# A change to a kernel

A Trainium2 kernel in raw Bass. Each change is traced through the code before it is run; then its result is given, and at the end why.

## The inputs

From the reference program:

~~~python
kernel_name = 'mk_adj_preln_d4_adj_r2_318d94'
~~~

The reference program's inputs, by name, type and shape:

~~~text
x: float32 [2048, 128]
adj: float32 [2048, 2048]
L1_gnn_W: float32 [128, 256]
L1_gnn_b: float32 [128]
L2_gnn_conv_w: float32 [7, 128, 128]
L2_gnn_conv_b: float32 [7, 128]
L2_gnn_pool_w: float32 [3, 128]
L2_gnn_bn_g: float32 [7, 128]
L2_gnn_bn_b: float32 [7, 128]
L3_gnn_weight: float32 [256, 128]
~~~

## The kernel

This version passes the check below. Parts that the changes do not touch are left out, as marked.

~~~python
import concourse.bass as bass
from concourse import mybir
from contextlib import ExitStack
F32 = mybir.dt.float32
F16 = mybir.dt.float16
BF16 = mybir.dt.bfloat16
I32 = mybir.dt.int32
U32 = mybir.dt.uint32
ALU = mybir.AluOpType
ACT = mybir.ActivationFunctionType
AX = mybir.AxisListType
P = 128
N0 = 2048
NL = [N0 >> l for l in range(4)]
TL = [n // P for n in NL]
QL = [max(1, n // 512) for n in NL]
CW = [min(512, n) for n in NL]
S = 2048.0
SY = 16.0
LN_EPS = 1e-5
BN_EPS = 1e-5
CLAMP = 9.0109139
PAY = 132
GL = [0, 1, 2, 3, 2, 1, 0]
class Banks:
    def __init__(self, full, free):
        self.full, self.free = full, free
        self.count = [0] * 8
        self.at = {}
        self.turn = {"aux": 0}
    def plan(self, stage, n, banks=None):
        for i in range(n):
            b = banks[i % len(banks)] if banks else 4 + self.turn["aux"] % 4
            if not banks:
                self.turn["aux"] += 1
            self.at[(stage, i)] = (b, self.count[b])
            self.count[b] += 1
    def bank(self, stage, i=0):
        return self.at[(stage, i)][0]
    def wait_free(self, pe, stage, i=0):
        b, nth = self.at[(stage, i)]
        if nth:
            pe.wait_ge(self.free[b], nth)
    def filled(self, ins, stage, i=0):
        ins.then_inc(self.full[self.at[(stage, i)][0]], 1)
    def wait_full(self, eng, stage, i=0):
        b, nth = self.at[(stage, i)]
        eng.wait_ge(self.full[b], nth + 1)
    def read(self, ins, stage, i=0):
        ins.then_inc(self.free[self.at[(stage, i)][0]], 1)
    def wait_read(self, eng, stage, i=0):
        b, nth = self.at[(stage, i)]
        eng.wait_ge(self.free[b], nth + 1)
class Steps:
    def __init__(self, eng, sem):
        self.eng, self.sem, self.n = eng, sem, 0
    def did(self, ins):
        ins.then_inc(self.sem, 1)
        self.n += 1
    def settle(self):
        self.eng.wait_ge(self.sem, self.n)
def graph_stack_kernel(nc, x, adj, sage_w, sage_b, conv_w, conv_b, pool_w, bn_g, bn_b, cat_w, out, debug=None):
    ctx = ExitStack()
    with ctx:
        def sb(name, shape, dt=F32):
            return ctx.enter_context(nc.sbuf_tensor(name, shape, dt))
        sems = {}
        def sem(name):
            if name not in sems:
                sems[name] = ctx.enter_context(nc.semaphore(name))
            return sems[name]
        atp_dram = [nc.dram_tensor(f"adjT_part{j}", [N0, N0], F16).ap() for j in range(2)]
        a_dram = {l: nc.dram_tensor(f"a{l}_rows", [NL[l], NL[l]], F32).ap() for l in (1, 2)}
        at_dram = {l: nc.dram_tensor(f"a{l}T_rows", [NL[l], NL[l]], F32).ap() for l in (1, 2)}
        sorted_dram = [nc.dram_tensor(f"sorted{l}", [NL[l], PAY], F32).ap() for l in range(3)]
        up_dram = [nc.dram_tensor(f"up{l}", [NL[l], P], F32).ap() for l in range(3)]
        ps = ctx.enter_context(nc.psum_tensor("ps", [P, 8, 512], F32))
        big = sb("big", [P, 32768])
        mid = sb("mid", [P, 14336])
        def view(base, kb, shape, dt=F32):
            size = 1
            for n in shape:
                size *= n
            words = size * (4 if dt in (F32, I32, U32) else 2) // 4
            a = base[:, int(kb * 256):int(kb * 256) + words]
            if dt != F32:
                a = a.bitcast(dt)
            if len(shape) == 2:
                a = a.rearrange("p (a b) -> p a b", a=shape[0])
            return a
        at_hi = view(big, 0, [16, N0], F16)
        at_lo = view(big, 64, [16, N0], F16)
        atp = [at_hi, at_lo]
        h_nat = view(mid, 0, [16, P])
        zT0 = view(mid, 8, [N0])
        hT = view(mid, 16, [N0])
        xh = view(mid, 24, [16, P], F16)
        xl = view(mid, 28, [16, P], F16)
        aT = {1: view(mid, 0, [8, NL[1]]), 2: view(mid, 40, [4, NL[2]]), 3: view(mid, 48, [2, NL[3]])}
        junk = view(mid, 32, [N0], BF16)
        cmp0 = [view(mid, 32, [N0], BF16), view(mid, 36, [N0], BF16)]
        iota16 = view(mid, 32, [N0], F16)
        dblk = view(mid, 36, [2, P])
        vec_rows = view(mid, 37, [P])[0:24, :]
        zeros = view(mid, 37.5, [P])
        sageb = view(mid, 38, [P])[0:1, :]
        colacc = view(mid, 40, [N0])
        xs0 = view(mid, 40, [8, PAY])
        feat1 = view(mid, 44.25, [NL[1]])
        ties = view(mid, 48, [P])
        pool_b = view(mid, 48.5, [P])
        below = view(mid, 49, [P])
        sagew = view(mid, 54, [256])
        sagewT = view(mid, 55, [256])
        diag = view(mid, 54, [4, P])
        catw = view(mid, 54, [2, P])
        srow0 = view(mid, 16, [N0])
        pay0 = view(mid, 0, [16, PAY])
        res0 = sb("res0", [P, N0])
        x_nat = sb("x_nat", [P, 16, P])
        ring = [view(mid, 8, [N0]), view(mid, 16, [N0]), view(mid, 24, [N0]), res0[:, :]]
        res = {0: res0[:, :], 1: view(mid, 36, [NL[1]]), 2: view(mid, 50, [NL[2]])}
        dn_row = {0: view(mid, 40, [N0]), 1: view(mid, 32, [NL[1]]), 2: view(mid, 52, [NL[2]]),
                  3: view(big, 127, [NL[3]])}
        sel_l = [view(big, 32 * j, [16, 1024], F16) for j in range(2)]
        sel_b = [[view(big, 64 + 8 * s + 4 * j, [16, P], F16) for j in range(2)] for s in range(3)]
# ... lines 127 to 141 left out
        def lsel(l):
            return view(big, 64, [TL[l], NL[l + 1]]), view(big, 80, [TL[l], NL[l + 1]])
# ... lines 144 to 146 left out
        minus_s = sb("minus_s", [P, P], F16)
        ones = sb("ones", [P, P])
# ... lines 149 to 168 left out
        perm = [sb(f"perm{l}", [P, TL[l] // 2], I32) for l in range(3)]
        permf = sb("permf", [P, 8])
        full = [sem(f"bank{b}_full") for b in range(8)]
        free = [sem(f"bank{b}_free") for b in range(8)]
        bk = Banks(full, free)
        accs = [0, 1, 2, 3]
        bk.plan("setup", 1)
        bk.plan("pnorm", 1)
        bk.plan("msg", 4, accs)
        bk.plan("adjT", 64)
        bk.plan("csum", 1)
        bk.plan("msg_nat", 4)
        bk.plan("hT1", 4)
        bk.plan("prod1", 4, accs)
        bk.plan("out1", 4)
        bk.plan("dnrow0", 4)
        bk.plan("hT2", 4)
        def plan_gcn(g):
            q = QL[GL[g]]
            bk.plan(f"y{g}", q)
            bk.plan(f"conv{g}", q, accs)
        def plan_pool(l):
            bk.plan(f"score{l}", QL[l], accs)
            bk.plan(f"scol{l}", 1)
            bk.plan(f"pay{l}", QL[l])
            bk.plan(f"rank{l}", 1)
            bk.plan(f"xs{l}", QL[l + 1])
        plan_gcn(0)
# ... lines 197 to 219 left out
                for rt in range(TL[l + 1]):
                    bk.plan(f"selL{l}_{rt}", QL[l])
                    bk.plan(f"selB{l}_{rt}", QL[l])
                for c in range(TL[l + 1]):
                    bk.plan(f"sel{l}_{c}", 1, [c % 4])
        for g, l in ((3, 2), (4, 1), (5, 0)):
            bk.plan(f"upnat{l}", QL[l + 1])
            bk.plan(f"upin{l}", QL[l])
            if l == 0:
                bk.plan("dnrow0b", 4)
            plan_gcn(g + 1)
        bk.plan("unet_nat", 4)
        bk.plan("hT3", 4)
        bk.plan("prod3", 4, accs)
        bk.plan("out3", 4)
        levels, down, up, convs = range(4), (1, 2), (2, 1, 0), range(7)
        signals = {
            "ln_mv": [(s, 16) for s in range(4)], "ln_std": [(s, 4) for s in range(4)],
            "ln_r": [(s, 4) for s in range(4)], "ln_h": [(s, 16) for s in range(4)],
            "x_hi": [(s, 4) for s in (1, 3)], "x_lo": [(s, 4) for s in (1, 3)],
            "y_hi": [(g, 16) for g in (0, 6)], "z": [(g, QL[GL[g]]) for g in convs],
            "bn_mv": [(g, 1) for g in convs], "bn_std": [(g, 1) for g in convs],
            "bn_par": [(g, 1) for g in convs], "bn": [(g, QL[GL[g]]) for g in convs],
            "vals": [(l, 1) for l in levels], "pay_index": [(l, 1) for l in levels],
            "srow": [(l, 1) for l in levels], "pool_b": [(l, 1) for l in levels],
            "cmp": [(l, 3 * TL[l] - 2) for l in levels], "cmp_used": [(l, TL[l] - 1) for l in levels],
            "perm": [(l, 1) for l in levels], "deg": [(l, 2) for l in levels],
            "deg_root": [(l, 1) for l in levels], "dn": [(l, 1) for l in levels],
            "dn_blocks": [("dnrow0", 16), ("dnrow1", 8), ("dnrow2", 4), ("dnrow3", 2), ("dnrow0b", 16)],
            "unit": [(l, TL[l]) for l in (1, 2, 3)], "sorted": [(l, 16 * TL[l]) for l in levels],
            "xs_in": [(l, 16) for l in levels], "aT_out": [(l, 16 * TL[l]) for l in down],
# ... lines 251 to 255 left out
        def at(name, stage, n):
            before = 0
            for s, total in signals[name]:
                if s == stage:
                    return sem(name), before + n
                before += total
            raise KeyError((name, stage))
        def aux(stage, i=0):
            return ps[:, bk.bank(stage, i), :]
        def xin_of(g):
            return {0: hT, 1: feat1, 2: feat2, 3: feat3, 4: xin, 5: xin, 6: hT}[g]
        def z_of(g):
            return zT0 if GL[g] == 0 else zTs
        def bn_out(g):
            return {0: res[0], 1: res[1], 2: res[2], 3: zTs, 4: zTs, 5: zTs, 6: zT0}[g]
        def scratch(l):
            if l == 0:
                return srow0, cmp0, pay0, xs0
            return srow_s, cmp_s, pay_s, xs_s
        def blk(t):
            return slice((t % 4) * P, (t % 4 + 1) * P)
        def chunk_tiles(l, q):
            return range(4 * q, min(4 * q + 4, TL[l]))
        def ring_row_in(eng, it):
            eng.wait_ge(sem(f"row_in{it % 4}"), 16 * (it // 4 + 1))
        def sel_read(eng, l, c):
            if l == 1:
                bk.wait_read(eng, f"sel0_{c}_0")
                bk.wait_read(eng, f"sel0_{c}_1")
            else:
                bk.wait_read(eng, f"sel{l - 1}_{c}")
        def cmps(l, t):
            return 3 * (t + 1) - 1 - (1 if t == TL[l] - 1 else 0)
        block = ctx.enter_context(nc.Block())
        @block.sync
        def _(sp):
# ... lines 292 to 296 left out
            sp.dma_start(sagew, sage_w).then_inc(sem("vec_in"), 16)
            for it in range(16):
                if it >= 4:
                    sp.wait_ge(sem("row_used_pe"), it - 3)
                    if it % 2:
                        sp.wait_ge(sem("rows_dve"), (it - 4) // 2 + 1)
                    else:
                        sp.wait_ge(sem("rows_act"), (it - 4) // 2 + 1)
                    sp.wait_ge(sem("colacc"), it - 3)
                sp.dma_start(ring[it % 4], adj[it * P:(it + 1) * P, :]).then_inc(sem(f"row_in{it % 4}"), 16)
                if it == 3:
                    sp.dma_start(cw[:, :, :], conv_w.rearrange("g c o -> c g o")).then_inc(sem("w_in"), 16)
                    sp.dma_start(sageb, sage_b.rearrange("(a o) -> a o", a=1)).then_inc(sem("w_in"), 16)
            sp.wait_ge(sem("zeros"), 1)
            for l in range(3):
                for t in range(TL[l + 1], TL[l]):
                    sp.dma_start(up_dram[l][t * P:(t + 1) * P, :], zeros).then_inc(sem("zeros_out"), 16)
            sp.wait_ge(sem("at_hi"), 64)
            bk.wait_read(sp, "adjT", 60)
            bk.wait_read(sp, "adjT", 61)
            bk.wait_read(sp, "adjT", 62)
            bk.wait_read(sp, "adjT", 63)
            for j in range(2):
                for jt in range(0, 16, 4):
                    sp.dma_start(atp_dram[j][jt * P:(jt + 4) * P, :].rearrange("(t p) k -> p t k", p=P),
                                 atp[j][:, jt:jt + 4, :]).then_inc(sem("at_out"), 16)
            def sorted_in(l):
                sp.wait_ge(*at("sorted", l, 16 * TL[l]))
                sp.dma_start(scratch(l)[3][:, 0:TL[l + 1], :],
                             sorted_dram[l][0:NL[l + 1], :].rearrange("(t p) d -> p t d", p=P))\
                    .then_inc(sem("xs_in"), 16)
            def rows_out(l):
                for c in range(TL[l]):
                    sp.wait_ge(*at("unit", l, c + 1))
                    sel_read(sp, l, c)
                    sp.dma_start(at_dram[l][c * P:(c + 1) * P, :], aT[l][:, c, :]).then_inc(sem("aT_out"), 16)
                for rt in range(TL[l]):
                    for q in range(QL[l]):
                        bk.wait_read(sp, f"nat{l}_{rt}", q)
                    sp.dma_start(a_dram[l][rt * P:(rt + 1) * P, :], nst[rt % 2][:, 0:NL[l]])\
                        .then_inc(sem(f"a_out_{rt % 2}"), 16)
            def up_out(l):
                for q in range(QL[l + 1]):
                    bk.wait_read(sp, f"upnat{l}", q)
                sp.dma_start(up_dram[l][0:NL[l + 1], :].rearrange("(t p) d -> p t d", p=P),
                             upn[:, 0:TL[l + 1], :]).then_inc(sem("up_out"), 16)
# ... lines 343 to 361 left out
            for q in range(4):
                bk.wait_full(sp, "dnrow0b", q)
            sp.dma_start(catw, cat_w.rearrange("(a c) o -> c a o", a=2)).then_inc(sem("catw_in"), 16)
            for q in range(4):
                bk.wait_read(sp, "out3", q)
# ... lines 367 to 370 left out
        def _(pool):
            for tile in (ident[:, :], ident16[:, :], plus_s[:, :], minus_s[:, :], below):
                nc.gpsimd.memset(tile, 0.0).then_inc(sem("cleared"), 1)
            nc.gpsimd.memset(ones[:, :], 1.0).then_inc(sem("ones"), 1)
            nc.gpsimd.memset(ones_bf[:, :], 1.0).then_inc(sem("ones"), 1)
            pool.wait_ge(sem("cleared"), 5)
            for tile, fill, op in ((ident[:, :], 1.0, ALU.not_equal), (ident16[:, :], 1.0, ALU.not_equal),
# ... lines 378 to 382 left out
            nc.gpsimd.iota(index_col[:, :], pattern=[[P, 16]], base=0, channel_multiplier=1,
                           allow_small_or_imprecise_dtypes=True).then_inc(sem("index_col"), 1)
            nc.gpsimd.memset(zeros, 0.0).then_inc(sem("zeros"), 1)
            pool.wait_ge(sem("consts"), 5)
            for it in range(16):
# ... lines 388 to 393 left out
                if it:
                    pool.wait_ge(sem("colacc"), it)
                    nc.gpsimd.tensor_tensor(colacc, colacc, a, ALU.add).then_inc(sem("colacc"), 1)
                else:
                    nc.gpsimd.tensor_copy(colacc, a).then_inc(sem("colacc"), 1)
            def gather(dst, src, index, done):
                nc.gpsimd.indirect_dma_start(
                    out=dst, out_offset=None, in_=src,
                    in_offset=bass.IndirectOffsetOnAxis(index, 0)).then_inc(done, 16)
            def scatter(l):
                pool.wait_ge(*at("pay_index", l, 1))
                for q in range(QL[l]):
                    bk.wait_read(pool, f"pay{l}", q)
                bk.wait_read(pool, f"rank{l}")
                for t in range(TL[l]):
                    nc.gpsimd.indirect_dma_start(
                        out=sorted_dram[l],
                        out_offset=bass.IndirectOffsetOnAxis(rank[l][:, t:t + 1].bitcast(U32), 0),
                        in_=scratch(l)[2][:, t, :], in_offset=None).then_inc(sem("sorted"), 16)
            def unit_diag(l, c):
                sel_read(pool, l, c)
                b = aT[l][:, c, c * P:(c + 1) * P]
                nc.gpsimd.affine_select(out=b, in_=b, compare_op=ALU.not_equal, fill=1.0,
                                        base=0, pattern=[[-1, P]], channel_multiplier=1)\
                    .then_inc(sem("unit"), 1)
            scatter(0)
            nc.gpsimd.iota(iota16, pattern=[[1, N0]], base=0, channel_multiplier=0,
                           allow_small_or_imprecise_dtypes=True).then_inc(sem("iota16"), 1)
            pool.wait_ge(*at("perm", 0, 1))
            pool.wait_ge(sem("at_out"), 128)
            def p0(c):
                return perm[0][:, c:c + 1].bitcast(U32)
            def gather_l0(rt):
                if rt >= 3:
                    bk.wait_full(pool, f"selL0_{rt - 3}", 3)
                gather(g_ring[rt % 3], adj, p0(rt), sem(f"g_in{rt % 3}"))
            def gather_b0(c):
                if c >= 2:
                    bk.wait_full(pool, f"selB0_{c - 2}", 3)
                for j in range(2):
                    gather(b_ring[c % 2][j], atp_dram[j], p0(c), sem(f"b_in{c % 2}"))
# ... lines 435 to 468 left out
        def _(act):
            def copy_out(stage, i, dst, src, **kw):
                bk.wait_full(act, stage, i)
                bk.read(nc.scalar.activation(dst, src, ACT.Copy, **kw), stage, i)
            def layernorm(s, split):
                def std(c):
                    cs = slice(4 * c, 4 * c + 4)
                    act.wait_ge(*at("ln_mv", s, 4 * c + 4))
                    nc.scalar.activation(lnp[:, 0, cs], mv[:, cs, 1], ACT.Sqrt, bias=eps[:, 0:1])\
                        .then_inc(sem("ln_std"), 1)
                def rest(c):
                    act.wait_ge(*at("ln_r", s, c + 1))
                    for t in range(4 * c, 4 * c + 4):
                        nc.scalar.activation(h_nat[:, t, :], x_nat[:, t, :], ACT.Relu,
                                             bias=lnp[:, 2, t:t + 1], scale=lnp[:, 1, t:t + 1])\
                            .then_inc(sem("ln_h"), 1)
                    if split:
                        act.wait_ge(*at("ln_h", s, 4 * c + 4))
                        nc.scalar.activation(xh[:, 4 * c:4 * c + 4, :], h_nat[:, 4 * c:4 * c + 4, :],
                                             ACT.Copy, scale=S).then_inc(sem("x_hi"), 1)
                std(0)
                for c in range(1, 4):
                    std(c)
                    rest(c - 1)
                rest(3)
            bk.wait_full(act, "setup")
            nc.scalar.activation(sagewT, aux("setup")[:, 0:256], ACT.Copy).then_inc(sem("sagewT"), 1)
            bk.read(nc.scalar.activation(cols[:, :], aux("setup")[:, 256:280], ACT.Copy), "setup")
            bk.wait_full(act, "pnorm")
# ... lines 498 to 517 left out
            def hT_out(stage):
                for q in range(4):
                    copy_out(stage, q, hT[:, q * 512:(q + 1) * 512], aux(stage, q))
            def product_out(stage):
                for q in range(4):
                    copy_out(stage, q, zT0[:, q * 512:(q + 1) * 512], ps[:, q, :], scale=1.0 / (S * S))
            def degree_root(l):
                act.wait_ge(*at("deg", l, 2))
                nc.scalar.activation(degs[:, 1, 0:TL[l]], degs[:, 0, 0:TL[l]], ACT.Sqrt)\
                    .then_inc(sem("deg_root"), 1)
            def dn_row_out(l, stage):
                for q in range(QL[l]):
                    copy_out(stage, q, dn_row[l][:, q * CW[l]:(q + 1) * CW[l]], aux(stage, q)[:, 0:CW[l]],
                             scale=1.0 / (S * SY) if l == 0 else 1.0)
            def conv(g):
                l, w = GL[g], CW[GL[g]]
                act.wait_ge(*at("dn", l, 1))
                if l == 0:
                    act.wait_ge(sem("dny"), 1)
                for q in range(QL[l]):
                    bk.wait_full(act, f"y{g}", q)
                    ts = chunk_tiles(l, q)
                    for t in ts:
                        src = aux(f"y{g}", q)[:, blk(t)]
                        if l == 0:
                            nc.scalar.activation(xh[:, t, :], src, ACT.Copy, scale=dny[:, t:t + 1])\
                                .then_inc(sem("y_hi"), 1)
                        else:
                            ins = nc.scalar.activation(ys[:, t, :], src, ACT.Copy, scale=dn[l][:, t:t + 1])
                            if t == ts[-1]:
                                bk.read(ins, f"y{g}", q)
                for q in range(QL[l]):
                    bk.wait_read(act, f"conv{g}", q)
                    z = z_of(g)[:, q * w:(q + 1) * w]
                    nc.scalar.activation(z, z, ACT.Identity if g == 6 else ACT.Relu, bias=cols[:, g:g + 1])\
                        .then_inc(sem("z"), 1)
                act.wait_ge(*at("bn_mv", g, 1))
                nc.scalar.activation(bnp[:, 2:3], bnp[:, 1:2], ACT.Sqrt, bias=eps[:, 1:2])\
                    .then_inc(sem("bn_std"), 1)
                act.wait_ge(*at("bn_par", g, 1))
                for q in range(QL[l]):
                    sl = slice(q * w, (q + 1) * w)
                    nc.scalar.activation(bn_out(g)[:, sl], z_of(g)[:, sl], ACT.Identity,
                                         bias=bnp[:, 5:6], scale=bnp[:, 4:5]).then_inc(sem("bn"), 1)
            def pooling(l):
                bk.wait_read(act, f"scol{l}")
# ... lines 564 to 566 left out
                for q in range(QL[l]):
                    bk.wait_full(act, f"pay{l}", q)
                    ts = chunk_tiles(l, q)
                    for t in ts:
                        ins = nc.scalar.activation(pay[:, t, 0:P], aux(f"pay{l}", q)[:, blk(t)],
                                                   ACT.Copy, scale=vals[:, t:t + 1])
                        if t == ts[-1]:
                            bk.read(ins, f"pay{l}", q)
                act.wait_ge(sem("index_col"), 1)
                nc.scalar.activation(pay[:, 0:TL[l], P:PAY],
                                     index_col[:, 0:TL[l]].unsqueeze(2).to_broadcast([P, TL[l], PAY - P]), ACT.Copy)\
                    .then_inc(sem("pay_index"), 1)
            def kept_features(l):
                dst = {0: feat1, 1: feat2, 2: feat3}[l]
                for q in range(QL[l + 1]):
                    w = CW[l + 1]
                    copy_out(f"xs{l}", q, dst[:, q * w:(q + 1) * w], aux(f"xs{l}", q)[:, 0:w])
            def natural_rows(l):
                for rt in range(TL[l]):
                    if rt >= 2 and l < 3:
                        act.wait_ge(*at(f"a_out_{rt % 2}", l, 16 * (rt // 2)))
                    w = CW[l]
                    for q in range(QL[l]):
                        bk.wait_full(act, f"nat{l}_{rt}", q)
                        bk.read(nc.scalar.activation(nst[rt % 2][:, q * w:(q + 1) * w],
                                                     aux(f"nat{l}_{rt}", q)[:, 0:w], ACT.Copy,
                                                     accum_out=rsum[l][:, rt, q:q + 1]), f"nat{l}_{rt}", q)
            layernorm(1, True)
            hT_out("hT1")
            product_out("prod1")
            degree_root(0)
            dn_row_out(0, "dnrow0")
            layernorm(2, False)
            hT_out("hT2")
            conv(0)
            pooling(0)
            kept_features(0)
            def sel_l0(rt):
                for q in range(4):
                    bk.wait_full(act, f"selL0_{rt}", q)
                    nc.scalar.activation(sel_l[0][:, 4 * q:4 * q + 4, rt * P:(rt + 1) * P],
                                         aux(f"selL0_{rt}", q).rearrange("p (a b) -> p a b", a=4), ACT.Copy, scale=S)\
                        .then_inc(sem("sel_hi"), 1)
            def sel_b0(c):
                if c >= 3:
                    for half in range(2):
                        bk.wait_full(act, f"sel0_{c - 3}_{half}")
                for q in range(2):
                    copy_out(f"selB0_{c}", q, sel_b[c % 3][0][:, 8 * q:8 * q + 8, :].rearrange("p a b -> p (a b)"),
                             aux(f"selB0_{c}", q).bitcast(F16))
            def sel0_out(c):
                for half in range(2):
                    copy_out(f"sel0_{c}_{half}", 0, aT[1][:, c, half * 512:(half + 1) * 512],
                             ps[:, bk.bank(f"sel0_{c}_{half}"), :], scale=1.0 / (S * S))
# ... lines 621 to 631 left out
            def up_natural(l):
                for q in range(QL[l + 1]):
                    n = len(chunk_tiles(l + 1, q))
                    copy_out(f"upnat{l}", q, upn[:, 4 * q:4 * q + n, :].rearrange("p a b -> p (a b)"),
                             aux(f"upnat{l}", q)[:, 0:n * P])
# ... lines 637 to 660 left out
        def _(dve):
            own = Steps(dve, sem("dve_own"))
            V = nc.vector
            V.memset(eps[:, 0:1], LN_EPS).then_inc(sem("eps"), 1)
            V.memset(eps[:, 1:2], BN_EPS).then_inc(sem("eps"), 1)
            def layernorm(s, ready, split):
                def moments(c):
                    ready(c)
                    for t in range(4 * c, 4 * c + 4):
                        own.did(V.bn_stats(stats[:, t, :], x_nat[:, t, :]))
                    own.settle()
                    for t in range(4 * c, 4 * c + 4):
                        V.bn_aggr(mv[:, t, :], stats[:, t, :]).then_inc(sem("ln_mv"), 1)
                def rest(c):
                    cs = slice(4 * c, 4 * c + 4)
                    dve.wait_ge(*at("ln_std", s, c + 1))
                    own.did(V.reciprocal(lnp[:, 1, cs], lnp[:, 0, cs]))
                    own.settle()
                    V.scalar_tensor_tensor(lnp[:, 2, cs], mv[:, cs, 0], -1.0, lnp[:, 1, cs], ALU.mult, ALU.mult)\
                        .then_inc(sem("ln_r"), 1)
                def low(c):
                    cs = slice(4 * c, 4 * c + 4)
                    dve.wait_ge(*at("x_hi", s, c + 1))
                    V.scalar_tensor_tensor(xl[:, cs, :].rearrange("p a b -> p (a b)"),
                                           h_nat[:, cs, :].rearrange("p a b -> p (a b)"), S,
                                           xh[:, cs, :].rearrange("p a b -> p (a b)"), ALU.mult, ALU.subtract)\
                        .then_inc(sem("x_lo"), 1)
                moments(0)
                for c in range(1, 4):
                    moments(c)
                    rest(c - 1)
                    if split and c >= 2:
                        low(c - 2)
                rest(3)
                if split:
                    low(2)
                    low(3)
# ... lines 698 to 700 left out
            own.did(V.reciprocal(rnorm[:, 0:3], rnorm[:, 3:6]))
            layernorm(0, lambda c: dve.wait_ge(sem("x_in"), 16), False)
            for it in range(16):
                for q in range(4):
# ... lines 705 to 723 left out
            for q in range(4):
# ... lines 725 to 728 left out
                bk.read(ins, "msg_nat", q)
            layernorm(1, lambda c: bk.wait_read(dve, "msg_nat", c), True)
            def degrees(l):
                n = TL[l]
                if l == 0:
                    dve.wait_ge(sem("rows_act"), 8)
                    dve.wait_ge(sem("rows_dve"), 8)
                    own.did(V.tensor_scalar(degs[:, 0, :], rows[:, :], 2.0, None, ALU.add))
                else:
                    for rt in range(n):
                        for q in range(QL[l]):
                            bk.wait_read(dve, f"nat{l}_{rt}", q)
                    if QL[l] == 2:
                        own.did(V.scalar_tensor_tensor(degs[:, 0, 0:n], rsum[l][:, :, 0], 1.0, rsum[l][:, :, 1],
                                                       ALU.add, ALU.add))
                    else:
                        own.did(V.tensor_scalar(degs[:, 0, 0:n], rsum[l][:, :, 0], 1.0, None, ALU.add))
                own.settle()
                V.tensor_scalar(degs[:, 2, 0:n], degs[:, 0, 0:n], 0.0, None, ALU.is_gt).then_inc(sem("deg"), 1)
                dve.wait_ge(*at("deg", l, 1))
                V.tensor_scalar(degs[:, 0, 0:n], degs[:, 0, 0:n], 1e-30, None, ALU.max).then_inc(sem("deg"), 1)
                dve.wait_ge(*at("deg_root", l, 1))
                own.did(V.reciprocal(degs[:, 1, 0:n], degs[:, 1, 0:n]))
                own.settle()
                V.tensor_tensor(dn[l][:, :], degs[:, 1, 0:n], degs[:, 2, 0:n], ALU.mult).then_inc(sem("dn"), 1)
                dve.wait_ge(*at("dn", l, 1))
                if l == 0:
                    V.tensor_scalar(dny[:, :], dn[0][:, :], SY, None, ALU.mult).then_inc(sem("dny"), 1)
            def dn_blocks(l, stage):
                for q in range(QL[l]):
                    if q:
                        bk.wait_full(dve, stage, q - 1)
                    for t in chunk_tiles(l, q):
                        V.tensor_scalar(diag[:, t % 4, :], ident[:, :], dn[l][:, t:t + 1], None, ALU.mult)\
                            .then_inc(sem("dn_blocks"), 1)
            for q in range(4):
                bk.wait_full(dve, "out1", q)
                xc = x_nat[:, 4 * q:4 * q + 4, :].rearrange("p a b -> p (a b)")
                bk.read(V.scalar_tensor_tensor(xc, aux("out1", q), 0.0, xc, ALU.max, ALU.add), "out1", q)
            degrees(0)
            dn_blocks(0, "dnrow0")
            layernorm(2, lambda c: bk.wait_read(dve, "out1", c), False)
            def conv(g, stage_dn):
                l, w = GL[g], CW[GL[g]]
                if l == 0:
                    for q in range(4):
                        dve.wait_ge(*at("y_hi", g, 4 * q + 4))
                        dve.wait_ge(sem("dny"), 1)
                        for t in chunk_tiles(0, q):
                            ins = V.scalar_tensor_tensor(xl[:, t, :], aux(f"y{g}", q)[:, blk(t)], dny[:, t:t + 1],
                                                         xh[:, t, :], ALU.mult, ALU.subtract)
                        bk.read(ins, f"y{g}", q)
                for q in range(QL[l]):
                    bk.wait_read(dve, stage_dn, q)
                    bk.wait_full(dve, f"conv{g}", q)
                    sl = slice(q * w, (q + 1) * w)
                    bk.read(V.tensor_tensor(z_of(g)[:, sl], ps[:, q, 0:w], dn_row[l][:, sl], ALU.mult), f"conv{g}", q)
                for q in range(QL[l]):
                    dve.wait_ge(*at("z", g, q + 1))
                    own.did(V.bn_stats(bnst[:, q, :], z_of(g)[:, q * w:(q + 1) * w]))
                own.settle()
                V.bn_aggr(bnp[:, 0:2], bnst[:, 0:QL[l], :]).then_inc(sem("bn_mv"), 1)
                dve.wait_ge(*at("bn_std", g, 1))
                own.did(V.reciprocal(bnp[:, 3:4], bnp[:, 2:3]))
                own.settle()
                own.did(V.tensor_tensor(bnp[:, 4:5], bnp[:, 3:4], cols[:, 7 + g:8 + g], ALU.mult))
                own.settle()
                own.did(V.tensor_tensor(bnp[:, 6:7], bnp[:, 0:1], bnp[:, 4:5], ALU.mult))
                own.settle()
                V.tensor_tensor(bnp[:, 5:6], cols[:, 14 + g:15 + g], bnp[:, 6:7], ALU.subtract)\
                    .then_inc(sem("bn_par"), 1)
            def pooling(l):
                n, w = NL[l], CW[l]
                srow, cmp, _, xs = scratch(l)
                V.tensor_scalar(pool_b, ones[:, :], cols[:, 21 + l:22 + l], None, ALU.mult).then_inc(sem("pool_b"), 1)
                for q in range(QL[l]):
                    bk.wait_full(dve, f"score{l}", q)
                    bk.read(V.tensor_scalar(srow[:, q * w:(q + 1) * w], ps[:, q, 0:w], rnorm[:, l:l + 1], CLAMP,
                                            ALU.mult, ALU.min), f"score{l}", q)
                for q in range(QL[l]):
                    bk.wait_read(dve, f"score{l}", q)
                V.tensor_scalar(srow[:, 0:n], srow[:, 0:n], -CLAMP, None, ALU.max).then_inc(sem("srow"), 1)
                bk.wait_full(dve, f"scol{l}")
                bk.read(V.tensor_copy(scol[:, 0:TL[l]], aux(f"scol{l}")[:, 0:TL[l]]), f"scol{l}")
# ... lines 813 to 840 left out
            def sel_l0(rt):
                dve.wait_ge(sem(f"g_in{rt % 3}"), 16 * (rt // 3 + 1))
                g = g_ring[rt % 3]
                V.scalar_tensor_tensor(g, iota16, permf[:, rt:rt + 1], g, ALU.is_equal, ALU.add)\
                    .then_inc(sem("g_unit"), 1)
            def sel_l0_low(rt):
                for q in range(4):
                    dve.wait_ge(sem("sel_hi"), 4 * rt + q + 1)
                    dst = [a[:, 4 * q:4 * q + 4, rt * P:(rt + 1) * P] for a in sel_l]
                    bk.read(V.scalar_tensor_tensor(dst[1], aux(f"selL0_{rt}", q).rearrange("p (a b) -> p a b", a=4),
                                                   S, dst[0], ALU.mult, ALU.subtract), f"selL0_{rt}", q)
            def sel_b0(c):
                if c >= 3:
                    for half in range(2):
                        bk.wait_full(dve, f"sel0_{c - 3}_{half}")
                for q in range(2):
                    bk.wait_full(dve, f"selB0_{c}", 2 + q)
                    bk.read(V.tensor_copy(sel_b[c % 3][1][:, 8 * q:8 * q + 8, :].rearrange("p a b -> p (a b)"),
                                          aux(f"selB0_{c}", 2 + q).bitcast(F16)), f"selB0_{c}", 2 + q)
# ... lines 860 to 896 left out
            for q in range(4):
                bk.wait_full(dve, "unet_nat", q)
                xc = x_nat[:, 4 * q:4 * q + 4, :].rearrange("p a b -> p (a b)")
                bk.read(V.tensor_tensor(xc, aux("unet_nat", q), xc, ALU.add), "unet_nat", q)
            layernorm(3, lambda c: bk.wait_read(dve, "unet_nat", c), True)
            for q in range(4):
                bk.wait_full(dve, "out3", q)
# ... lines 904 to 906 left out
        def _(pe):
            T = nc.tensor
            def transposes(stage, q, src, n):
                bk.wait_free(pe, stage, q)
                for i in range(n):
                    ins = T.transpose(aux(stage, q)[:, i * P:(i + 1) * P], src(i), ident[:, :])
                bk.filled(ins, stage, q)
            pe.wait_ge(sem("consts"), 5)
            pe.wait_ge(sem("ones"), 2)
            pe.wait_ge(sem("vec_in"), 80)
            T.transpose(aux("setup")[:, 0:128], sagew[:, 0:128], ident[:, :])
# ... lines 918 to 950 left out
            def to_natural(stage, ready, src, l):
                for q in range(QL[l]):
                    ready(q)
                    transposes(stage, q, lambda i: src[:, (4 * q + i) * P:(4 * q + i + 1) * P],
                               len(chunk_tiles(l, q)))
            def h_transposed(s):
                for q in range(4):
                    pe.wait_ge(*at("ln_h", s, 4 * q + 4))
                    transposes(f"hT{s}", q, lambda i: h_nat[:, 4 * q + i, :], 4)
            def product(stage, ready, correction, passes):
                for q in range(4):
                    bk.wait_free(pe, stage, q)
                def step(k, pairs, start=False, stop=False):
                    for n, (j, xx) in enumerate(pairs):
                        for q in range(4):
                            ins = T.matmul(ps[:, q, :], xx[:, k, :], atp[j][:, k, q * 512:(q + 1) * 512],
                                           start=start and n == 0, stop=stop and n == len(pairs) - 1,
                                           skip_group_check=True)
                            if stop and n == len(pairs) - 1:
                                bk.filled(ins, stage, q)
                for s, (wait, pairs) in enumerate(passes):
                    wait()
                    last = s == len(passes) - 1
                    for c in range(4):
                        if s == 0:
                            ready(c)
                        a, b = 4 * c, 4 * c + 4
                        if s == 0 and c == 0:
                            step(0, pairs, start=True)
                            a = 1
                        if last and c == 3:
                            b = 15
                        with pe.Fori(a, b) as k:
                            step(k, pairs)
                    if last:
                        for k in range(16):
                            for xx in (xh, xl):
                                T.matmul(ps[:, k // 4, blk(k)], xx[:, k, :], correction[:, :],
                                         start=False, stop=False, skip_group_check=True)
                        step(15, pairs, stop=True)
            both = [(0, xh), (0, xl), (1, xh)]
            def x_ready(s):
                def wait(c):
                    pe.wait_ge(*at("x_hi", s, c + 1))
                    pe.wait_ge(*at("x_lo", s, c + 1))
                return wait
            to_natural("msg_nat", lambda q: bk.wait_read(pe, "msg", q), zT0, 0)
            h_transposed(1)
            for q in range(4):
                bk.wait_read(pe, "adjT", 60 + q)
            pe.wait_ge(sem("at_hi"), 64)
            product("prod1", x_ready(1), minus_s, [(lambda: None, both)])
            def dense_out(s, w1, w2, bias):
                for q in range(4):
                    bk.wait_read(pe, f"hT{s}", q)
                    bk.wait_read(pe, f"prod{s}", q)
                    bk.wait_free(pe, f"out{s}", q)
                    for t in range(4 * q, 4 * q + 4):
                        o, c = aux(f"out{s}", q)[:, blk(t)], slice(t * P, (t + 1) * P)
                        T.matmul(o, hT[:, c], w1, start=True, stop=False)
                        ins = T.matmul(o, zT0[:, c], w2, start=False, stop=bias is None)
                        if bias is not None:
                            ins = T.matmul(o, ones[0:1, :], bias, start=False, stop=True)
                    bk.filled(ins, f"out{s}", q)
            def repeat_dn(l, stage):
                for q in range(QL[l]):
                    pe.wait_ge(*at("dn_blocks", stage, chunk_tiles(l, q)[-1] + 1))
                    bk.wait_free(pe, stage, q)
                    bk.filled(T.matmul(aux(stage, q)[:, 0:CW[l]], ones[:, :],
                                       diag[:, 0:len(chunk_tiles(l, q)), :].rearrange("p a b -> p (a b)"),
                                       start=True, stop=True), stage, q)
            pe.wait_ge(sem("sagewT"), 1)
            pe.wait_ge(sem("w_in"), 32)
            dense_out(1, sagewT[:, 0:128], sagewT[:, 128:256], sageb)
            repeat_dn(0, "dnrow0")
            h_transposed(2)
            def conv(g, ready, passes=None):
                l, w = GL[g], CW[GL[g]]
                for q in range(QL[l]):
                    ready(q)
                    bk.wait_free(pe, f"y{g}", q)
                    for t in chunk_tiles(l, q):
                        ins = T.matmul(aux(f"y{g}", q)[:, blk(t)], xin_of(g)[:, t * P:(t + 1) * P], cw[:, g, :],
                                       start=True, stop=True)
                    bk.filled(ins, f"y{g}", q)
                if l == 0:
                    product(f"conv{g}", lambda c: bk.wait_read(pe, f"y{g}", c), plus_s,
                            passes or [(lambda: None, both)])
                    return
                for q in range(QL[l]):
                    bk.wait_free(pe, f"conv{g}", q)
                for k in range(TL[l]):
                    if k % 4 == 0:
                        bk.wait_read(pe, f"y{g}", k // 4)
                    if k == TL[l] - 1:
                        for kk in range(TL[l]):
                            T.matmul(ps[:, kk // 4, blk(kk)], ys[:, kk, :], ident[:, :], start=False, stop=False,
                                     skip_group_check=True)
                    for q in range(QL[l]):
                        ins = T.matmul(ps[:, q, 0:w], ys[:, k, :], aT[l][:, k, q * w:(q + 1) * w],
                                       start=(k == 0), stop=(k == TL[l] - 1), skip_group_check=True)
                        if k == TL[l] - 1:
                            bk.filled(ins, f"conv{g}", q)
            def pooling(l):
# ... lines 1055 to 1079 left out
                for q in range(QL[l + 1]):
                    transposes(f"xs{l}", q, lambda i: xs[:, 4 * q + i, 0:P], len(chunk_tiles(l + 1, q)))
            conv(0, lambda q: bk.wait_read(pe, "hT2", q))
            pooling(0)
            def sel_l0(rt):
                pe.wait_ge(sem("g_unit"), rt + 1)
                for q in range(4):
                    transposes(f"selL0_{rt}", q, lambda i: g_ring[rt % 3][:, (4 * q + i) * P:(4 * q + i + 1) * P], 4)
            def sel_b0(c):
                pe.wait_ge(sem(f"b_in{c % 2}"), 32 * (c // 2 + 1))
                for q in range(4):
                    bk.wait_free(pe, f"selB0_{c}", q)
                    o = aux(f"selB0_{c}", q).bitcast(F16)
                    for i in range(8):
                        k = 8 * (q % 2) + i
                        ins = T.transpose(o[:, i * P:(i + 1) * P], b_ring[c % 2][q // 2][:, k * P:(k + 1) * P],
                                          ident16[:, :])
                    bk.filled(ins, f"selB0_{c}", q)
            def sel_product(c, halves):
                for q in range(4):
                    bk.wait_read(pe, f"selB0_{c}", q)
                for half in halves:
                    bk.wait_free(pe, f"sel0_{c}_{half}")
                def step(k, start=False, stop=False):
                    for n, (jb, jl) in enumerate(((0, 0), (0, 1), (1, 0))):
                        for half in halves:
                            ins = T.matmul(ps[:, bk.bank(f"sel0_{c}_{half}"), :], sel_b[c % 3][jb][:, k, :],
                                           sel_l[jl][:, k, half * 512:(half + 1) * 512],
                                           start=start and n == 0, stop=stop and n == 2, skip_group_check=True)
                            if stop and n == 2:
                                bk.filled(ins, f"sel0_{c}_{half}")
# ... lines 1111 to 1132 left out
            for l in (1, 2, 3):
# ... lines 1134 to 1140 left out
                repeat_dn(l, f"dnrow{l}")
                conv(l, lambda q: bk.wait_read(pe, f"xs{l - 1}", q))
                if l == 3:
                    break
# ... lines 1145 to 1165 left out
            for g, l in ((3, 2), (4, 1), (5, 0)):
                to_natural(f"upnat{l}", lambda q: pe.wait_ge(*at("bn", g, q + 1)), bn_out(g), l + 1)
                pe.wait_ge(*at("up_in", l, 16 * TL[l]))
                un = h_nat if l == 0 else upn
                for q in range(QL[l]):
                    transposes(f"upin{l}", q, lambda i: un[:, 4 * q + i, :], len(chunk_tiles(l, q)))
                if l == 0:
                    repeat_dn(0, "dnrow0b")
                    conv(6, lambda q: bk.wait_read(pe, "upin0", q),
                         [(lambda: pe.wait_ge(sem("at_hi_back"), 64), both[:2]),
                          (lambda: pe.wait_ge(sem("at_lo_back"), 64), both[2:])])
                else:
                    conv(g + 1, lambda q: bk.wait_read(pe, f"upin{l}", q))
            to_natural("unet_nat", lambda q: pe.wait_ge(*at("bn", 6, q + 1)), zT0, 0)
            h_transposed(3)
            product("prod3", x_ready(3), minus_s, [(lambda: None, both)])
            pe.wait_ge(sem("catw_in"), 16)
            dense_out(3, catw[:, 0, :], catw[:, 1, :], None)
_INS = ["x", "adj", "L1_gnn_W", "L1_gnn_b", "L2_gnn_conv_w", "L2_gnn_conv_b", "L2_gnn_pool_w",
        "L2_gnn_bn_g", "L2_gnn_bn_b", "L3_gnn_weight"]
def kernel(**inputs):
    import numpy as _np
    import concourse.bacc as _bacc
    from concourse import mybir as _mybir
    from concourse.bass_utils import run_bass_kernel_spmd as _run
    nc = _bacc.Bacc("TRN2", target_bir_lowering=False, num_devices=1)
    arrays, args = {}, []
    for name in _INS:
        a = _np.ascontiguousarray(inputs[name])
        arrays[f"in_{name}"] = a
        args.append(nc.dram_tensor(f"in_{name}", a.shape, _mybir.dt.from_np(a.dtype), kind="ExternalInput").ap())
    args.append(nc.dram_tensor("out", (N0, P), F32, kind="ExternalOutput").ap())
    graph_stack_kernel(nc, *args)
    r = _run(nc, [arrays], core_ids=[0])
    return r.results[0]["out"]
~~~

## The check

Each version is built for the chip and then run in the instruction-level simulator with its race detector on. The run must end, and the outputs must be finite and agree with the reference within bounds. A version can fail by a data race, a semaphore race, a deadlock, NaN or inf, wrong values, a read of memory that it has not written, or a refusal by the build. The simulator fills memory that was never written with NaN and refuses most reads of bytes that still belong to an earlier tile.

## Change 1, to the kernel above

~~~diff
--- before.py
+++ after.py
@@ -103,7 +103,7 @@
         dblk = view(mid, 36, [2, P])
         vec_rows = view(mid, 37, [P])[0:24, :]
         zeros = view(mid, 37.5, [P])
-        sageb = view(mid, 38, [P])[0:1, :]
+        sageb = view(mid, 38, [P])
         colacc = view(mid, 40, [N0])
         xs0 = view(mid, 40, [8, PAY])
         feat1 = view(mid, 44.25, [NL[1]])
@@ -111,7 +111,8 @@
         pool_b = view(mid, 48.5, [P])
         below = view(mid, 49, [P])
         sagew = view(mid, 54, [256])
-        sagewT = view(mid, 55, [256])
+        sagewT = view(mid, 53, [256])
+        biased = view(mid, 50, [4, P])
         diag = view(mid, 54, [4, P])
         catw = view(mid, 54, [2, P])
         srow0 = view(mid, 16, [N0])
@@ -178,10 +179,10 @@
         bk.plan("adjT", 64)
         bk.plan("csum", 1)
         bk.plan("msg_nat", 4)
+        bk.plan("prod1", 4, accs)
         bk.plan("hT1", 4)
-        bk.plan("prod1", 4, accs)
+        bk.plan("dnrow0", 4)
         bk.plan("out1", 4)
-        bk.plan("dnrow0", 4)
         bk.plan("hT2", 4)
         def plan_gcn(g):
             q = QL[GL[g]]
@@ -229,8 +230,8 @@
                 bk.plan("dnrow0b", 4)
             plan_gcn(g + 1)
         bk.plan("unet_nat", 4)
+        bk.plan("prod3", 4, accs)
         bk.plan("hT3", 4)
-        bk.plan("prod3", 4, accs)
         bk.plan("out3", 4)
         levels, down, up, convs = range(4), (1, 2), (2, 1, 0), range(7)
         signals = {
@@ -306,7 +307,7 @@
                 sp.dma_start(ring[it % 4], adj[it * P:(it + 1) * P, :]).then_inc(sem(f"row_in{it % 4}"), 16)
                 if it == 3:
                     sp.dma_start(cw[:, :, :], conv_w.rearrange("g c o -> c g o")).then_inc(sem("w_in"), 16)
-                    sp.dma_start(sageb, sage_b.rearrange("(a o) -> a o", a=1)).then_inc(sem("w_in"), 16)
+                    sp.dma_start(sageb, sage_b.partition_broadcast(P)).then_inc(sem("bias_in"), 16)
             sp.wait_ge(sem("zeros"), 1)
             for l in range(3):
                 for t in range(TL[l + 1], TL[l]):
@@ -592,10 +593,10 @@
                                                      aux(f"nat{l}_{rt}", q)[:, 0:w], ACT.Copy,
                                                      accum_out=rsum[l][:, rt, q:q + 1]), f"nat{l}_{rt}", q)
             layernorm(1, True)
+            degree_root(0)
             hT_out("hT1")
+            dn_row_out(0, "dnrow0")
             product_out("prod1")
-            degree_root(0)
-            dn_row_out(0, "dnrow0")
             layernorm(2, False)
             hT_out("hT2")
             conv(0)
@@ -761,13 +762,20 @@
                     for t in chunk_tiles(l, q):
                         V.tensor_scalar(diag[:, t % 4, :], ident[:, :], dn[l][:, t:t + 1], None, ALU.mult)\
                             .then_inc(sem("dn_blocks"), 1)
+            degrees(0)
+            dn_blocks(0, "dnrow0")
+            dve.wait_ge(sem("bias_in"), 16)
             for q in range(4):
                 bk.wait_full(dve, "out1", q)
+                if q:
+                    dve.wait_ge(sem("x_out1"), q)
                 xc = x_nat[:, 4 * q:4 * q + 4, :].rearrange("p a b -> p (a b)")
-                bk.read(V.scalar_tensor_tensor(xc, aux("out1", q), 0.0, xc, ALU.max, ALU.add), "out1", q)
-            degrees(0)
-            dn_blocks(0, "dnrow0")
-            layernorm(2, lambda c: bk.wait_read(dve, "out1", c), False)
+                bk.read(V.tensor_tensor(biased, aux("out1", q).rearrange("p (a b) -> p a b", a=4),
+                                        sageb.unsqueeze(1).to_broadcast([P, 4, P]), ALU.add), "out1", q)
+                bk.wait_read(dve, "out1", q)
+                V.scalar_tensor_tensor(xc, biased.rearrange("p a b -> p (a b)"), 0.0, xc, ALU.max, ALU.add)\
+                    .then_inc(sem("x_out1"), 1)
+            layernorm(2, lambda c: dve.wait_ge(sem("x_out1"), c + 1), False)
             def conv(g, stage_dn):
                 l, w = GL[g], CW[GL[g]]
                 if l == 0:
@@ -995,12 +1003,12 @@
                     pe.wait_ge(*at("x_lo", s, c + 1))
                 return wait
             to_natural("msg_nat", lambda q: bk.wait_read(pe, "msg", q), zT0, 0)
-            h_transposed(1)
             for q in range(4):
                 bk.wait_read(pe, "adjT", 60 + q)
             pe.wait_ge(sem("at_hi"), 64)
             product("prod1", x_ready(1), minus_s, [(lambda: None, both)])
-            def dense_out(s, w1, w2, bias):
+            h_transposed(1)
+            def dense_out(s, w1, w2):
                 for q in range(4):
                     bk.wait_read(pe, f"hT{s}", q)
                     bk.wait_read(pe, f"prod{s}", q)
@@ -1008,9 +1016,7 @@
                     for t in range(4 * q, 4 * q + 4):
                         o, c = aux(f"out{s}", q)[:, blk(t)], slice(t * P, (t + 1) * P)
                         T.matmul(o, hT[:, c], w1, start=True, stop=False)
-                        ins = T.matmul(o, zT0[:, c], w2, start=False, stop=bias is None)
-                        if bias is not None:
-                            ins = T.matmul(o, ones[0:1, :], bias, start=False, stop=True)
+                        ins = T.matmul(o, zT0[:, c], w2, start=False, stop=True)
                     bk.filled(ins, f"out{s}", q)
             def repeat_dn(l, stage):
                 for q in range(QL[l]):
@@ -1020,9 +1026,9 @@
                                        diag[:, 0:len(chunk_tiles(l, q)), :].rearrange("p a b -> p (a b)"),
                                        start=True, stop=True), stage, q)
             pe.wait_ge(sem("sagewT"), 1)
-            pe.wait_ge(sem("w_in"), 32)
-            dense_out(1, sagewT[:, 0:128], sagewT[:, 128:256], sageb)
             repeat_dn(0, "dnrow0")
+            dense_out(1, sagewT[:, 0:128], sagewT[:, 128:256])
+            pe.wait_ge(sem("w_in"), 16)
             h_transposed(2)
             def conv(g, ready, passes=None):
                 l, w = GL[g], CW[GL[g]]
@@ -1177,10 +1183,10 @@
                 else:
                     conv(g + 1, lambda q: bk.wait_read(pe, f"upin{l}", q))
             to_natural("unet_nat", lambda q: pe.wait_ge(*at("bn", 6, q + 1)), zT0, 0)
+            product("prod3", x_ready(3), minus_s, [(lambda: None, both)])
             h_transposed(3)
-            product("prod3", x_ready(3), minus_s, [(lambda: None, both)])
             pe.wait_ge(sem("catw_in"), 16)
-            dense_out(3, catw[:, 0, :], catw[:, 1, :], None)
+            dense_out(3, catw[:, 0, :], catw[:, 1, :])
 _INS = ["x", "adj", "L1_gnn_W", "L1_gnn_b", "L2_gnn_conv_w", "L2_gnn_conv_b", "L2_gnn_pool_w",
         "L2_gnn_bn_g", "L2_gnn_bn_b", "L3_gnn_weight"]
 def kernel(**inputs):
~~~

### Trace

1. Hunks in order.
   - `sageb` becomes 128 partitions wide at 38 KiB of `mid`.
   - `sagewT` moves from 55 to 53 KiB, and `biased` [4,128] fp32 is new at 50 KiB.
   - Plan order becomes prod1, hT1, dnrow0, out1, hT2; later prod3 comes before hT3.
   - The `sage_b` DMA becomes a partition broadcast on `bias_in`, so `w_in` loses 16.
   - ACT runs `degree_root(0)`, hT1, dnrow0, prod1.
   - DVE runs `degrees(0)` and `dn_blocks` before out1. Out1 becomes an add into `biased`, then a max/add into `x_nat` on `x_out1`. LN2 waits on `x_out1`.
   - PE runs prod1, hT1, dnrow0, out1 without the bias matmul, `w_in` 16, hT2; at the end prod3, hT3, out3.

2. Bytes of `mid`. `sageb` takes 38 to 38.5 KiB. Its neighbours are `vec_rows` 37 to 37.5 and `zeros` 37.5 to 38, so they do not touch. `cmp0[1]` and `res[1]` cover 36 to 40, but are written from pooling(0) and level 1 on, after DVE has left out1. `colacc` starts at 40. `sageb` is disjoint from the rings at 8, 16 and 24.

3. `biased` is 4*128*4 = 2048 bytes, 50 to 52 KiB. `below` ends at 49.5 and `sagewT` begins at 53. Overlapping names are `res[2]` at 50 and, for `sagewT`, `dn_row[2]` at 52 to 54; both belong to level 2. Views declared in lines 127 to 141 are not visible; nothing printed uses 50 to 54 during the first layer.

4. Does the earlier `dn_blocks` overwrite live weights? `diag` is 54 to 56 KiB. The old `sagewT` at 55 to 56 would have been overwritten before `dense_out` reads it; at 53 to 54 it is clear. `sagew` at 54 to 55 is read only by the setup transposes. DVE reaches `dn_blocks` after reading msg_nat, which PE filled after setup, and matmuls finish in program order. `sagewT` itself is written by ACT with `.then_inc(sem("sagewT"), 1)`, and PE waits for 1 before use.

5. Bank planning. setup is turn 0, pnorm 1, adjT 2 to 65, csum 66 (bank 6), msg_nat 67 to 70 on banks 7,4,5,6. hT1, dnrow0, out1 and hT2 each take 7,4,5,6 in turn. PE fills msg_nat, hT1, dnrow0, out1, hT2, so nth rises in fill order. prod1 sits on 0 to 3 after msg either way. At the end unet_nat, hT3, out3 keep their auxiliary order, and prod3 uses banks 0 to 3. The number of auxiliary turns is unchanged, so later stages keep their banks.

6. Can a `free` wait be met by another read? On bank 7, dnrow0 q0 is filled only after ACT's hT1 q0 read; out1 q0 only after ACT's dnrow0 q0 read; hT2 q0 only after DVE's out1 q0 read. Each count has one possible source. DVE's `bk.wait_read(dve, "out1", q)` therefore means exactly its own add.

7. Cycle search over the first layer. PE prod1 needs x_hi and x_lo from LN1, which ACT and DVE finish without PE beyond msg_nat. ACT then waits at `degree_root(0)` for deg 2, which DVE gives straight after LN1. DVE needs rows_act 8 and rows_dve 8, complete in the adjacency phase, then deg_root, which ACT returns. PE fills hT1 and ACT copies it.

8. The dnrow0 handshake. DVE makes four blocks, PE waits for dn_blocks 4 and fills q0, DVE waits for full q0 and writes blocks 5 to 8, and so to 16. PE's q0 needs hT1 q0 freed, which is ACT's preceding work. DVE never needs ACT's dnrow0 copy here. ACT copies dnrow0, then prod1. PE out1 q0 needs hT1 q0 read, prod1 q0 read and dnrow0 q0 freed, all delivered. ACT then stands in LN2 `std(0)`, fed by DVE after `x_out1` 1. No cycle appears.

9. Does postponing `h_transposed(1)` endanger `h_nat`? Its next writer is ACT's LN2, which follows `hT_out("hT1")`, and that waits for all four hT1 fills. The transposes are finished. `zT0` is overwritten by `product_out`, whose full prod1 comes after the msg_nat transposes in PE order. ACT's `dn_row[0]` writes at 40 to 48 cover `colacc`, read by csum earlier on PE; full dnrow0 is later than that.

10. DVE out1 loop. q=0: waits bias_in 16 and full out1, adds into `biased`, waits for the read count, then writes `xc` with x_out1 = 1. q=1: waits x_out1 >= 1 before reusing `biased`, so the same-engine write after read is held. q=3: waits 3, ends at 4. The same-engine read after write of `biased` needs a semaphore per the Trainium skill's VectorE page, and `wait_read` supplies it. LN2 chunk c waits x_out1 c+1, completion of the actual `x_nat` write; waiting on the bank read would now be too weak, and the hunk replaced it.

11. Is `x_nat` still being read by LN1 on ACT when `xc` is written? PE waits ln_h 16 before hT1's last chunk and out1 follows, so those reads are done.

12. Operands. The add has one PSUM input [128,4,128], one SBUF broadcast with step 0 in the middle, and an fp32 SBUF output, all at partition 0. The PSUM skill page allows one PSUM tensor input for VectorE. `biased` is contiguous, so its flattening is legal. Out blocks hold nodes on partitions and features on the free axis, so a row repeated on every partition is the old `ones[0:1,:]` product. Value is max(out + b, 0) + x, as before.

13. Accumulation groups: `start=True` on hT, `stop=True` on zT0, one block at a time, so no open group is cut by the next start. For out3 nothing changes, since bias was None.

14. Semaphores. `bias_in` has one DMA of 16 and a wait of 16. `w_in` prints one remaining increment, and PE's `wait_ge(w_in, 16)` precedes conv(0), the first use of `cw`. The old wait of 32 stood before dense_out, which does not read `cw`. Another wait of 32 in a left-out line cannot be excluded. `x_out1` is used by DVE alone.

15. `degrees(0)` moved earlier: `rows` is covered by its two waits. `degs` has `own.settle()` and deg waits; `dn` is waited before `dny` and the diagonals.

16. Tail. PE prod3 needs x_hi/x_lo of LN3, with ACT's order after LN3 partly left out. If ACT copies hT3 first, PE fills it after prod3 without needing prod3 read, because banks 0 to 3 are disjoint from 4 to 7. If prod3 is copied first, it is already full. `zT0` was read by unet_nat before prod3. hT's old content was read by conv6. Both orders run.

17. Numerics: one fp32 add replaces a fp32 K=1 product; a rank could change only on near-equal scores.

18. Weighing: no fault is found. The riskiest access is DVE's use of `biased` and the moved `sagewT` beside `diag`. The first is closed by `bk.wait_read(dve, "out1", q)` with `x_out1`, the second by the move to 53 KiB. Remaining risk lies in unseen views at 50 to 54 KiB and unseen waits on `w_in`. A pass is forecast.

Verdict before the run: it passes the check (chance of passing: 87 in 100).

### Result

The version passed the check.

## Why change 1 passed

A near version failed with a data race:

~~~text
RaceCondition: Single-core race (core 0)
WRITE(mid) without proper synchronization with prior op READ(mid) which is DVE instruction #206, but this WRITE is only synchronized with DVE instructions through #205.
Prior Instruction I-1877 : DVE TensorScalarPtr wait:S[bank7_free]>=20 out=[dt.float32@x_nat_set:[[2048, 128], [1, 512]]] in=[dt.float32@mid_set+12800:[[14336, 128], [1, 512]], 0, dt.float32@x_nat_set:[[2048, 128], [1, 512]]] op0=AluOpType.max reverse0=False op1=AluOpType.add reverse1=False apply_transpose=False is_tensor_scalar_addr=False is_scalar_tensor_tensor=True is_tensor_tensor_scan=False negate_second_output=False  update:S[x_out1]++1
[cut]
~~~

From that version to this one:

~~~diff
--- before.py
+++ after.py
@@ -768,4 +768,6 @@
             for q in range(4):
                 bk.wait_full(dve, "out1", q)
+                if q:
+                    dve.wait_ge(sem("x_out1"), q)
                 xc = x_nat[:, 4 * q:4 * q + 4, :].rearrange("p a b -> p (a b)")
                 bk.read(V.tensor_tensor(biased, aux("out1", q).rearrange("p (a b) -> p a b", a=4),
~~~

The easiest place to break is the reuse of `biased`, one buffer at 50 KiB of `mid`. Each trip of DVE's out1 loop writes it with `V.tensor_tensor(biased, ...)` and reads it with the `V.scalar_tensor_tensor` that updates `xc`. `bk.wait_read(dve, "out1", q)` orders the write before the read within a trip. It does not cover that read against the next trip's write. Only `if q: dve.wait_ge(sem("x_out1"), q)` does, since the reader increments `x_out1`.

The near version lacks those two lines. Its message names the reader, DVE #206: input `mid_set+12800` is 50 KiB in fp32 words, the update is `x_out1`, and the wait `bank7_free>=20` is trip q=0, because out1 q0 is the twentieth use of bank 7. The write is synchronized only through #205, likely the first trip's add. The printed message is cut before the writer; it is likely the q=1 add.

The deciding rule comes from the message: a DVE write over bytes that an earlier DVE instruction read needs a wait that covers that reader's completion, or an explicit drain. The Trainium skill's VectorE page measures a stale same-engine read after write. It does not measure this write after read, so the chip's behaviour here is not run.

Weights are safe too: `sagewT` ends at 54 KiB, where `diag` begins.

The trace in hindsight. The forecast was right. Step 10 decided it: it found the wait `x_out1 >= 1` before `biased` is reused at q=1 and said what it holds back, which is exactly what the near version lacks. Recounting bank 7 gives sixteen adjT uses, then msg_nat, hT1, dnrow0 and out1 q0, twenty in all, in agreement with steps 5 and 6 and with the message. Steps 3 and 14 left unseen views and unseen `w_in` waits open, and step 16 covered both possible ACT orders without seeing the lines; the pass settles these for the simulator. The near-equal score doubt of step 17 stayed within the check's bounds on its inputs.

To carry over. When a change adds one scratch buffer that a loop writes and then reads on VectorE, check two orders, each held by a wait or an explicit drain: write to read within a trip, and the last reader's completion before the next trip's write. A wait on the producer's bank semaphore gives only the first.
